# A change to a kernel

A Trainium2 kernel in raw Bass. Each change is traced through the code before it is run; then its result is given, and at the end why.

## The inputs

From the reference program:

~~~python
kernel_name = 'mk_decoder_postln_d1_seqx_r4_6f8ad3'
~~~

The reference program's inputs, by name, type and shape:

~~~text
x: float32 [1, 2048, 256]
ctx_1024: float32 [1, 1601, 256]
mask_Bx1x1xS2_bf1: bool [1, 1, 1, 1601]
L0_attn_qkv_w: float32 [768, 256]
L0_attn_proj_w: float32 [256, 256]
L0_attn_proj_b: float32 [256]
L0_attn_slopes: float32 [16]
L0_xattn_Wq: float32 [256, 256]
L0_xattn_Wk: float32 [256, 256]
L0_xattn_Wv: float32 [256, 256]
L0_xattn_Wo: float32 [256, 256]
L0_ffn_router_w: float32 [8, 256]
L0_ffn_w1: float32 [8, 1024, 256]
L0_ffn_b1: float32 [8, 1024]
L0_ffn_w2: float32 [8, 256, 1024]
L0_ffn_b2: float32 [8, 256]
~~~

## The kernel

This version passes the check below. Parts that the changes do not touch are left out, as marked.

~~~python
from contextlib import ExitStack
import concourse.bass as bass
from concourse import mybir
import numpy as np
ALU = mybir.AluOpType
ACT = mybir.ActivationFunctionType
AX = mybir.AxisListType
F32 = mybir.dt.float32
F32R = mybir.dt.float32r
BF16 = mybir.dt.bfloat16
U8 = mybir.dt.uint8
I32 = mybir.dt.int32
P = 128
N = 2048
C = 256
# ... lines 16 to 20 left out
TT = N // P
QB = 512
NQB = N // QB
E = 8
F = 1024
FT = F // P
SB = 256
HB2 = SB // P
# ... lines 29 to 34 stand in the diff
PB = FT // 2
PARTS = 3
MASK_ROW = 12
S0 = 13
HL = 2
BIAS_ROWS = 4
PAIR_ROWS = 3 * D
M_ROWS = BIAS_ROWS + PAIR_ROWS
S_ROWS = M_ROWS + HL
HALF = N // 2
# ... lines 45 to 47 left out
PRING = 12
XRING = CT * N // QB
SBANKS = 3
RSLOTS = 2
TABLE = N - P + HALF
XCH = 402
MASKED = -1.0e38
SCALE = float(D) ** -0.5
# ... lines 56 to 60 left out
class Plan:
# ... lines 62 to 69 left out
    def first(self, slot):
        return self.nm * slot // self.nb
    def fills(self, first, end, ahead, swap=0):
# ... lines 73 to 108 left out
    def shift_end(self, h):
        if isinstance(h, int) and h == 0:
            return self.nm + 1
        before = h - 1
# ... lines 113 to 115 left out
    def max_end(self, h):
        if isinstance(h, int) and h == 0:
            return self.nm
        before = h - 1
        items = self.head_items(before if isinstance(before, int) else 1)
        at = [i[0] == "max" and i[3] == 1 for i in items]
        return self.ring_before(before) + len(at) - at[::-1].index(True)
SELF = Plan(TT, QB, True)
CROSS = Plan(NXP // P, XCH, False)
def layer(nc, x, xT, ctxT, mask, wqkvT, wrotT, wpT, bp, slopes, xwqT, xwkT, xwvT, xwoT, rT, w1T, b1T, w2T, b2,
          cosT, sinT, constQ, constQX, constKL, constK0, ones3, ident, identb, dist, distT, sel, pick, out):
    with ExitStack() as ctx:
        def sb(name, shape, dt=F32):
            return ctx.enter_context(nc.sbuf_tensor(name, shape, dt))
        def ps(name, shape, dt=F32):
            return ctx.enter_context(nc.psum_tensor(name, shape, dt))
        def sem(name):
            return ctx.enter_context(nc.semaphore(name))
        X = sb("X", [P, TT, C])
        AT = sb("AT", [P, TT, C])
        XT = sb("XT", [P, CT, N])
# ... lines 137 to 139 left out
        rS = sb("rS", [P, CT, E])
        idf = sb("idf", [P, P])
        stats = sb("stats", [P, 2, 6])
        agg = sb("agg", [P, 2, 2])
        var = sb("var", [P, 2, 5])
# ... lines 145 to 152 stand in the diff
        VA = arena[:, 0:TT * C].rearrange("p (t c) -> p t c", c=C)
        VX = arena[:, TT * C:(TT + NXP // P) * C].rearrange("p (t c) -> p t c", c=C)
        CX = arena[:, (TT + NXP // P) * C:].rearrange("p (k n) -> p k n", k=CT)
        oper = sb("oper", [P, RING * (HALF + N)], F32R)
        QO = oper[:, 0:RING * HALF].rearrange("p (r n) -> p r n", r=RING)
        KO = oper[:, RING * HALF:].rearrange("p (r n) -> p r n", r=RING)
        flatX = X[:, :, :].rearrange("p t c -> p (t c)")
        cosS = flatX[:, 0:N]
        sinS = flatX[:, N:2 * N]
        late = sb("late", [P, PRING - XRING, QB])
        flatXT = XT[:, :, :].rearrange("p k n -> p (k n)")
        PT = [flatXT[:, i * QB:(i + 1) * QB] for i in range(XRING)] + [late[:, i, :] for i in range(PRING - XRING)]
        QF = late[:, 0:3, :]
        ATT = late[:, :, :].rearrange("p (b k) n -> p b k n", b=2)
        scratch = late[:, 3, :]
        VS = sb("VS", [P, RING, TT, 2 * D])
        DB = sb("DB", [P, RING, P])
        flatAT = AT[:, :, :].rearrange("p t c -> p (t c)")
        T1 = flatAT[:, 0:2 * QB].rearrange("p (b n) -> p b n", b=2)
        T2 = flatAT[:, 2 * QB:4 * QB].rearrange("p (b n) -> p b n", b=2)
        slopeF = flatAT[0:6 * H, 4 * QB:4 * QB + N]
# ... lines 174 to 177 left out
        base = sb("base", [P, TABLE])
# ... lines 179 to 181 left out
        OS = sb("OS", [P, QB])
# ... lines 183 to 189 left out
        rows = sb("rows", [65, N])
# ... lines 191 to 206 left out
        sb = persistent
        W1 = sb("W1", [P, 2, CT, F])
        W2 = sb("W2", [P, 2, FT, C])
        XS = sb("XS", [P, XSLOTS, HB2, C])
        XST = sb("XST", [P, 2, CT, SB])
        HID = sb("HID", [P, 2, FT, SB])
# ... lines 213 to 251 stand in the diff
        aggF = sb("aggF", [P, TT, 2])
        varF = sb("varF", [P, 6, TT])
        banks = ps("banks", [P, 8 * QB])
        B = [banks[:, i * QB:(i + 1) * QB] for i in range(8)]
        S = B[0:SBANKS]
        R = [banks[:, (SBANKS + 2 * i) * QB:(SBANKS + 2 * i + 2) * QB] for i in range(RSLOTS)]
        OA = B[7]
        O = B[6:8]
        qD = nc.dram_tensor("qD", [HL, C, N], F32).ap()
        kD = nc.dram_tensor("kD", [HL, C, N], F32).ap()
        qxD = nc.dram_tensor("qxD", [HL, C, N], F32).ap()
        kxD = nc.dram_tensor("kxD", [HL, C, NXP], F32).ap()
        slD = nc.dram_tensor("slD", [6 * H, N], F32).ap()
        negD = nc.dram_tensor("negD", [1, N], F32).ap()
# ... lines 266 to 303 left out
        s_xn = sem("stream_normed")
        s_grp = sem("group_variance_ready")
        s_gsd = sem("group_deviation_ready")
        s_gsc = sem("group_scales_ready")
# ... lines 308 to 317 stand in the diff
        s_own = sem("tile_experts_ready")
        s_w1 = [sem(f"first_weights_loaded{i}") for i in range(2)]
        s_w2 = [sem(f"second_weights_loaded{i}") for i in range(2)]
        s_xs = [sem(f"slot_rows_loaded{i}") for i in range(XSLOTS)]
        s_blank = sem("blank_rows_ready")
        s_xnd = sem("stream_rows_stored")
        s_hot = sem("slot_digits_spread")
        s_own1 = sem("slot_owners_ready")
        s_own2 = sem("slot_gates_ready")
        s_idx = sem("owner_rows_ready")
        s_gateS = sem("slot_gates_saved")
        s_gtv = sem("gate_values_spread")
# ... lines 330 to 515 left out
        def _(pool):
# ... lines 517 to 531 left out
            pool.iota(base[:, :], pattern=[[1, TABLE]], base=P - N, channel_multiplier=-1,
                      allow_small_or_imprecise_dtypes=True).then_inc(s_base, 1)
# ... lines 534 to 541 left out
            def attention(A, plan, V):
# ... lines 543 to 549 left out
                def table(h, c, piece):
                    lo, hi = cuts[piece], cuts[piece + 1]
                    dst = table0 if isinstance(h, int) and h == 0 else tables[c]
                    pool.tensor_tensor(dst[:, lo:hi], base[:, lo:hi], sl8[:, bass.ds(h, 1)].to_broadcast([P, hi - lo]),
                                       ALU.mult).then_inc(A.table, 1)
# ... lines 555 to 583 left out
                if alibi:
# ... lines 585 to 599 left out
                    pool.tensor_tensor(X[:, :, :], X[:, :, :], bpS[:, :].unsqueeze(1).to_broadcast([P, TT, C]), ALU.add).then_inc(s_xb, 1)
# ... lines 601 to 610 left out
            for r in range(RING):
                for g in range(2):
                    pool.tensor_scalar(QO[64 * g:64 * g + 1, r, :], base[64 * g:64 * g + 1, 0:HALF], 0.0, 1.0,
                                       ALU.mult, ALU.add).then_inc(s_qone, 1)
                    pool.wait_ge(s_qone, 2 * r + g + 1)
            pool.wait_ge(SA.pv, SELF.nb * H)
            attention(XA, CROSS, VX)
# ... lines 618 to 638 stand in the diff
                    pool.indirect_dma_start(XS[:, i % XSLOTS, j, :], None, xnD[:, :],
                                            bass.IndirectOffsetOnAxis(ap=owner[:, blk:blk + 1], axis=0)).then_inc(s_xs[i % XSLOTS], 16)
            pool.wait_ge(s_xnd, 16 * 2 * (TT + 1))
            pool.wait_ge(s_idx, 1)
            for i in range(XSLOTS):
                gather(i)
            for i in range(NTILES):
                if i + XSLOTS < NTILES:
                    pool.wait_ge(s_xst, i + 1)
                    gather(i + XSLOTS)
                for j in range(HB2):
# ... lines 650 to 653 left out
                    pool.indirect_dma_start(sumD[:, :], bass.IndirectOffsetOnAxis(ap=owner[:, blk:blk + 1], axis=0),
                                            YS[:, i % 2, j, :], None, compute_op=ALU.add).then_inc(s_add, 16)
        @block.tensor
        def _(pe):
            def prep(items, first):
                for n, (kind, half, c0, w) in enumerate(items):
                    i = first + n
# ... lines 661 to 664 left out
                    for k in range(CT):
                        mm = pe.matmul(B[2 * (i % 2)][:, 0:w], wt[:, k, off + half * P:off + (half + 1) * P],
                                       src[:, k, c0:c0 + w], start=(k == 0), stop=(k == CT - 1))
                    if kind in "qk":
                        for k in range(CT):
                            mm = pe.matmul(B[2 * (i % 2) + 1][:, 0:w], wrot[:, k, off + half * P:off + (half + 1) * P],
                                           src[:, k, c0:c0 + w], start=(k == 0), stop=(k == CT - 1))
                    mm.then_inc(s_prep, 1)
            def v_proj(src, wt, off, n, first):
                for t in range(n):
# ... lines 675 to 677 left out
                    for k in range(CT):
                        mm = pe.matmul(B[4 + i % 2][:, 0:C], src[:, k, t * P:(t + 1) * P], wt[:, k, off:off + C],
                                       start=(k == 0), stop=(k == CT - 1))
                    mm.then_inc(s_v, 1)
# ... lines 682 to 689 left out
            def attention(A, plan):
                alibi = A is SA
                nk, ch = plan.nk, plan.chunk
                def ring_item(item, pos, bank, h, c):
# ... lines 694 to 697 left out
                    if kind == "max":
# ... lines 699 to 703 left out
                        for n in range(2):
                            k0 = (2 * b + n) * ch
                            mm = pe.matmul(slot[:, n * QB:n * QB + ch], QO[64 * g:64 * g + M_ROWS, c2, col:col + P],
# ... lines 707 to 713 left out
                    else:
                        pe.wait_ge(A.saved, h + (1 + ahead))
                        for t in range(4):
                            mm = pe.transpose(slot[:, t * P:(t + 1) * P], OS[:, t * P:(t + 1) * P], idf[:, :])
# ... lines 718 to 738 left out
                def pv_batch(b, h, c):
# ... lines 740 to 742 left out
                    for n in range(4):
                        qb = plan.order(b)[n]
                        mm = pe.matmul(OA[32 * qb:32 * qb + 32, :], VS[:, c, b, :], PT[(c * plan.nu + 4 * b + n) % PRING],
                                       start=(b == 0), stop=(b + 1 == nk), skip_group_check=True)
                    mm.then_inc(A.pv, 1)
                def step(h, c, turn):
                    whole = isinstance(h, int)
                    first = whole and h == 0
# ... lines 751 to 787 left out
            def project_norm(call, A, plan, w):
                pe.wait_ge(A.freed, plan.ring_before(H) + 1)
                b0 = call * NG * CT
                def turn_heads(g):
                    if g:
                        pe.wait_ge(s_att, b0 + CT * g)
                    for k in range(CT):
                        for q in range(GT4):
                            mm = pe.transpose(B[k][:, q * P:(q + 1) * P], AT[:, GT4 * g + q, k * P:(k + 1) * P], idf[:, :])
                        mm.then_inc(s_tr, 1)
                def project(g):
# ... lines 799 to 801 left out
                    for q in range(GT4):
                        for k in range(CT):
                            mm = pe.matmul(B[2 + q // 2][:, q % 2 * C:(q % 2 + 1) * C], ATT[:, g % 2, k, q * P:(q + 1) * P],
                                           w[:, k, :], start=(k == 0), stop=(k == CT - 1), skip_group_check=True)
                        if q % 2:
                            mm.then_inc(s_pj, 1)
                def turn_stream(g):
# ... lines 809 to 811 left out
                    for k in range(CT):
                        for q in range(GT4):
                            mm = pe.transpose(B[4 + k][:, q * P:(q + 1) * P], X[:, GT4 * g + q, k * P:(k + 1) * P], idf[:, :])
                        mm.then_inc(s_xt, 1)
                def router(g):
                    pe.wait_ge(s_xts, b0 + CT * (g + 1))
                    for t in range(GT4 * g, GT4 * (g + 1)):
                        for k in range(CT):
                            mm = pe.matmul(B[7][:, t * E:(t + 1) * E], XT[:, k, t * P:(t + 1) * P], rS[:, k, :],
                                           start=(k == 0), stop=(k == CT - 1), skip_group_check=True)
                    if g + 1 == NG:
                        mm.then_inc(s_log, 1)
# ... lines 824 to 843 left out
            pe.wait_ge(s_xts, NG * CT)
            prep(PREP2, NPREP)
            pe.wait_ge(s_prepfree, NPREP + len(PREP2))
            pe.wait_ge(s_mrow, 16 * 2 * RING)
# ... lines 848 to 866 stand in the diff
            HB, OB = B[0:4], B[4:6]
            def transpose_tile(i):
                pe.wait_ge(s_xs[i % XSLOTS], 16 * HB2 * (i // XSLOTS + 1))
                if i >= 1:
                    pe.wait_ge(s_xss, i)
                for k in range(CT):
                    for j in range(HB2):
                        mm = pe.transpose(B[6][:, k * SB + j * P:k * SB + (j + 1) * P], XS[:, i % XSLOTS, j, k * P:(k + 1) * P], idf[:, :])
                mm.then_inc(s_xst, 1)
            def first_layer(i):
# ... lines 877 to 879 left out
                for n in range(PB):
                    if i >= 1:
                        pe.wait_ge(s_gelu, (i - 1) * PB + n + 1)
                    for q in range(2):
                        f = 2 * n + q
                        for k in range(CT):
                            mm = pe.matmul(HB[n][:, q * SB:(q + 1) * SB], W1[:, b, k, f * P:(f + 1) * P], XST[:, b, k, :],
                                           start=(k == 0), stop=(k == CT - 1), skip_group_check=True)
                    mm.then_inc(s_hid, 1)
            def second_layer(i):
# ... lines 890 to 892 left out
                for j in range(HB2):
                    if i >= 1:
                        pe.wait_ge(s_yrd, (i - 1) * HB2 + j + 1)
                    for f in range(FT):
                        mm = pe.matmul(OB[j][:, 0:C], HID[:, b, f, j * P:(j + 1) * P], W2[:, b, f, :],
                                       start=(f == 0), stop=(f == FT - 1))
                    mm.then_inc(s_moe, 1)
# ... lines 900 to 908 left out
        def _(act):
# ... lines 910 to 916 left out
            def v_save(V, n, first):
                for t in range(n):
                    i = first + t
                    act.wait_ge(s_v, i + 1)
                    act.activation(V[:, t, :], B[4 + i % 2][:, 0:C], ACT.Copy).then_inc(s_vs, 1)
            HB = B[0:4]
# ... lines 923 to 926 left out
            def attention(A, plan):
# ... lines 928 to 932 left out
                def step(h, c, turn):
                    first = isinstance(h, int) and h == 0
                    for u in range(plan.nu):
# ... lines 936 to 941 left out
                        act.activation(PT[(c * plan.nu + u) % PRING], S[(c * plan.nu + u) % SBANKS],
                                       ACT.Exp).then_inc(A.exps, 1)
# ... lines 944 to 950 left out
            def transposes(call):
                b0 = call * NG * CT
                def save_heads(g):
                    for k in range(CT):
# ... lines 955 to 957 left out
                        act.activation(ATT[:, g % 2, k, :], B[k][:, :], ACT.Copy).then_inc(s_att, 1)
                def save_stream(g):
                    for k in range(CT):
                        act.wait_ge(s_xt, b0 + CT * g + k + 1)
                        act.activation(XT[:, k, GT4 * g * P:GT4 * (g + 1) * P], B[4 + k][:, :], ACT.Copy).then_inc(s_xts, 1)
                save_heads(0)
                save_heads(1)
                for g in range(NG):
# ... lines 966 to 971 left out
                    for q in range(GT4):
                        act.activation(X[:, GT4 * g + q, :], X[:, GT4 * g + q, :], ACT.Identity, bias=varG[:, p, 5, q:q + 1],
                                       scale=varG[:, p, 4, q:q + 1]).then_inc(s_xn, 1)
                    if g >= 1:
                        save_stream(g - 1)
                save_stream(NG - 1)
            attention(SA, SELF)
            transposes(0)
# ... lines 980 to 987 stand in the diff
                    act.wait_ge(s_hid, (i - 1) * PB)
                act.activation(XST[:, i % 2, :, :].rearrange("p k n -> p (k n)"), B[6][:, 0:CT * SB], ACT.Copy).then_inc(s_xss, 1)
            def normalize(g):
                act.wait_ge(s_nF, g + 1)
                for t in range(4 * g, 4 * g + 4):
                    act.activation(X[:, t, :], AT[:, t, :], ACT.Identity, bias=varF[:, 5, t:t + 1],
                                   scale=varF[:, 4, t:t + 1]).then_inc(s_outn, 1)
            save_rows(0)
            for i in range(NTILES):
                b = i % 2
                act.wait_ge(s_w1[b], 32 * (i // 2 + 1))
                for n in range(PB):
# ... lines 1000 to 1002 left out
                    for q in range(2):
                        f = 2 * n + q
                        ins = act.activation(HID[:, b, f, :], HB[n][:, q * SB:(q + 1) * SB], ACT.Gelu, bias=b1E[:, b, f:f + 1])
                    ins.then_inc(s_gelu, 1)
                if i + 1 < NTILES:
                    save_rows(i + 1)
            for g in range(TT // 4):
                cols = slice(4 * g, 4 * g + 4)
# ... lines 1011 to 1016 left out
        def _(dve):
            links = {}
            def link(ins, s):
                links[s] = links.get(s, 0) + 1
                ins.then_inc(s, 1)
                dve.wait_ge(s, links[s])
            def prep(items, first):
                n = len(items)
                for s in range(n + 1):
                    if s < n:
                        i = first + s
                        kind, half, c0, w = items[s]
# ... lines 1029 to 1031 left out
                        if kind in "qk":
# ... lines 1033 to 1035 left out
                            ins = dve.tensor_tensor(T2[:, i % 2, 0:w], B[2 * (i % 2) + 1][:, 0:w], sinS[:, c0:c0 + w], ALU.mult)
                            ins.then_inc(s_prepfree, 1)
                            dve.wait_ge(s_prepfree, i + 1)
                            dve.tensor_tensor(QF[:, i % 3, 0:w], T1[:, i % 2, 0:w], T2[:, i % 2, 0:w], ALU.add).then_inc(s_q, 1)
                        else:
                            dve.tensor_scalar(QF[:, i % 3, 0:w], B[2 * (i % 2)][:, 0:w], SCALE if kind == "xq" else 1.0, None,
                                              ALU.mult).then_inc(s_prepfree, 1)
                            dve.wait_ge(s_prepfree, i + 1)
                            dve.sem_inc(s_q, 1)
                    if s >= 1:
                        i, w = first + s - 1, items[s - 1][3]
                        dve.wait_ge(s_hi, i + 1)
                        dve.tensor_tensor(parts[:, i % 3, 1, 0:w], QF[:, i % 3, 0:w], parts[:, i % 3, 0, 0:w].bitcast(F32),
                                          ALU.subtract).then_inc(s_lo, 1)
# ... lines 1050 to 1070 left out
            def attention(A, plan):
                alibi = A is SA
                ch = plan.chunk
                def ring_item(item, pos, bank, h, c):
# ... lines 1075 to 1083 left out
                    if kind == "max":
# ... lines 1085 to 1087 left out
                        elif not biased:
                            dve.tensor_reduce(CM[:, a, b:b + 1], slot, AX.X, ALU.max).then_inc(A.freed, 1)
                        else:
                            src = table0 if isinstance(h, int) and h + ahead == 0 else tables[(c + ahead) % RING]
                            at = x0 + N - P
                            dve.tensor_tensor_reduce(skip[bank % 2], slot, src[:, at:at + HALF], 1.0, -3.0e38,
                                                     ALU.add, ALU.max, CM[:, a, b:b + 1]).then_inc(A.freed, 1)
                        if edge == "last":
                            n = (h + ahead) * 2
                            dve.wait_ge(A.freed, pos + 1)
                            dve.tensor_reduce(NM[:, :], CM[:, :, :], AX.X, ALU.max, negate=True).then_inc(A.chain, 1)
# ... lines 1099 to 1101 left out
                            dve.tensor_tensor(SHW[:, TT:2 * TT].bitcast(F32R), NM[:, :], SHW[:, 0:TT], ALU.subtract).then_inc(A.cols, 1)
# ... lines 1103 to 1106 left out
                    else:
                        v = slot[:, 0:QB].rearrange("p (r q j) -> p r q j", r=4, q=4)
                        dve.reciprocal(RC[:, :, :, :], v[:, :, :, D:D + 1]).then_inc(A.sums, 1)
                        dve.wait_ge(A.sums, h + (1 + ahead))
                        dve.tensor_tensor(AT[:, :, bass.ds((h + ahead) * D, D)].rearrange("p (q r) d -> p r q d", r=4),
                                          v[:, :, :, 0:D], RC[:, :, :, :].to_broadcast([P, 4, 4, D]), ALU.mult).then_inc(A.freed, 1)
                def step(h, c, turn):
                    pos, bank, off = plan.ring_before(h), plan.static_before(h, c), 0
                    for b in range(plan.nb):
                        if alibi:
                            tile = S[(c * plan.nu + 4 * b) % SBANKS][:, b % 4 * P:(b % 4 + 1) * P]
                            dve.wait_ge(A.scores, plan.nu * h + (4 * b + 1))
                            dve.tensor_tensor(tile, tile, DB[:, c, :], ALU.add).then_inc(A.biased, 1)
# ... lines 1120 to 1129 left out
            def group_norms(call):
                for g in range(NG):
                    p = g % 2
                    for h in range(2):
                        t0 = GT4 * g + 2 * h
                        y = X[:, t0:t0 + 2, :].rearrange("p t c -> p (t c)")
                        dve.wait_ge(s_pj, (call * NG + g) * 2 + h + 1)
                        dve.tensor_tensor(y, B[2 + h][:, :], y, ALU.add).then_inc(s_pjr, 1)
                    dve.wait_ge(s_pjr, (call * NG + g + 1) * 2)
                    for q in range(GT4):
                        link(dve.bn_stats(statsG[:, q, :], X[:, GT4 * g + q, :]), s_ln)
                    for q in range(GT4):
                        link(dve.bn_aggr(aggG[:, p, q, :], statsG[:, q, :]), s_ln)
                    dve.tensor_scalar(varG[:, p, 0, :], aggG[:, p, :, 1], EPS, None, ALU.add).then_inc(s_grp, 1)
                    dve.wait_ge(s_gsd, call * NG + g + 1)
                    link(dve.reciprocal(varG[:, p, 2, :], varG[:, p, 1, :]), s_ln)
                    link(dve.tensor_tensor(varG[:, p, 3, :], varG[:, p, 2, :], varG[:, p, 2, :], ALU.mult), s_ln)
                    link(dve.tensor_tensor(varG[:, p, 3, :], varG[:, p, 3, :], varG[:, p, 0, :], ALU.mult), s_ln)
                    link(dve.tensor_scalar(varG[:, p, 3, :], varG[:, p, 3, :], -0.5, 1.5, ALU.mult, ALU.add), s_ln)
                    link(dve.tensor_tensor(varG[:, p, 4, :], varG[:, p, 2, :], varG[:, p, 3, :], ALU.mult), s_ln)
                    dve.scalar_tensor_tensor(out=varG[:, p, 5, :], in0=aggG[:, p, :, 0], scalar=-1.0, in1=varG[:, p, 4, :],
                                             op0=ALU.mult, op1=ALU.mult).then_inc(s_gsc, 1)
# ... lines 1152 to 1154 left out
            prep(PREP2, NPREP)
            attention(XA, CROSS)
            group_norms(1)
            gc = [0]
            def glink(ins):
# ... lines 1160 to 1248 stand in the diff
                    blk = i * HB2 + j
                    dve.wait_ge(s_moe, blk + 1)
                    if i == 0 or j == 0:
                        dve.wait_ge(s_w2[i % 2], 32 * (i // 2 + 1))
                    dve.tensor_tensor(YB[:, j, :], B[4 + j][:, 0:C], b2E[:, i % 2, :], ALU.add).then_inc(s_yrd, 1)
# ... lines 1254 to 1256 left out
                    dve.tensor_scalar(YS[:, i % 2, j, :], YB[:, j, :], gateS[:, blk:blk + 1], None, ALU.mult).then_inc(s_ysv, 1)
            def spread(g):
# ... lines 1259 to 1263 left out
                dve.tensor_scalar(varF[:, 0, 4 * g:4 * g + 4], aggF[:, 4 * g:4 * g + 4, 1], EPS, None, ALU.add).then_inc(s_varF, 1)
            def scales(g):
                c = slice(4 * g, 4 * g + 4)
                dve.wait_ge(s_sdF, g + 1)
                link(dve.reciprocal(varF[:, 2, c], varF[:, 1, c]), s_ln)
                link(dve.tensor_tensor(varF[:, 3, c], varF[:, 2, c], varF[:, 2, c], ALU.mult), s_ln)
                link(dve.tensor_tensor(varF[:, 3, c], varF[:, 3, c], varF[:, 0, c], ALU.mult), s_ln)
                link(dve.tensor_scalar(varF[:, 3, c], varF[:, 3, c], -0.5, 1.5, ALU.mult, ALU.add), s_ln)
                link(dve.tensor_tensor(varF[:, 4, c], varF[:, 2, c], varF[:, 3, c], ALU.mult), s_ln)
                dve.scalar_tensor_tensor(out=varF[:, 5, c], in0=aggF[:, c, 0], scalar=-1.0, in1=varF[:, 4, c],
                                         op0=ALU.mult, op1=ALU.mult).then_inc(s_nF, 1)
# ... lines 1275 to 1279 left out
def _tables():
# ... lines 1281 to 1289 left out
    hi, lo = pos // P * P, pos % P
# ... lines 1291 to 1339 left out
~~~

## The check

Each version is built for the chip and then run in the instruction-level simulator with its race detector on. The run must end, and the outputs must be finite and agree with the reference within bounds. A version can fail by a data race, a semaphore race, a deadlock, NaN or inf, wrong values, a read of memory that it has not written, or a refusal by the build. The simulator fills memory that was never written with NaN and refuses most reads of bytes that still belong to an earlier tile. The race detector takes semaphore waits and drains, with what follows from them, as order. Queue order serves between TensorE's matmuls and transposes, except in the row-tile case below; on another engine it does not order a compute instruction's write after an earlier compute instruction's read, whatever the distance. It also counts as data races, when nothing orders them, two engines on one PSUM bank and 32-partition quadrant, reads included; two matmuls from different row tiles of one tiling mode into one bank and quadrant; and two Pool instructions in which different Q7 cores both read or both write the same 16 partitions, the cores being counted from each operand's start partition. A wait on an engine's compute instruction covers its earlier compute instructions. Most reads of SBUF or PSUM bytes last written under another tensor's name are refused, padding included.

## Change 1, to the kernel above

~~~diff
--- before.py
+++ after.py
@@ -29,6 +29,7 @@
 NTILES = 2 * N // SB + E - 1
 NSLOT = NTILES * SB
 NBLK = NSLOT // P
+STEPS = N // SB
 ROWS = N + P
 XSLOTS = 4
 ROUND = 12582912.0
@@ -145,8 +146,6 @@
         statsG = sb("statsG", [P, GT4, 6])
         aggG = sb("aggG", [P, 2, GT4, 2])
         varG = sb("varG", [P, 2, 6, GT4])
-        G = sb("G", [P, TT, E])
-        top = sb("top", [P, TT, 1])
         persistent, sb = sb, lambda name, shape, dt=F32: attention_memory.enter_context(nc.sbuf_tensor(name, shape, dt))
         attention_memory = ExitStack()
         arena = sb("arena", [P, (TT + NXP // P) * C + CT * NXP])
@@ -213,39 +212,56 @@
         YB = sb("YB", [P, HB2, C])
         YS = sb("YS", [P, 2, HB2, C])
         b2E = sb("b2E", [P, 2, C])
-        L = sb("L", [P, TT, E])
-        rank = sb("rank", [P, TT, E])
-        cmp_ = sb("cmp", [P, TT, E])
-        beat = sb("beat", [P, TT, E])
-        before = sb("before", [P, 2, TT, E])
-        held = sb("held", [P, E])
-        lower = sb("lower", [P, P])
-        ones = sb("ones", [P, P])
-        steps = sb("steps", [P, E])
-        over = sb("over", [P, E, E])
-        tiles = sb("tiles", [P, E])
-        ends = sb("ends", [P, 2, E])
-        start = sb("start", [P, E])
-        place = sb("place", [P, TT, E])
-        chosen = sb("chosen", [P, 2, TT])
-        gate2 = sb("gate2", [P, 2, TT])
         count = sb("count", [1, NTILES])
         past = sb("past", [1, NTILES, E])
-        ownF = sb("ownF", [1, NTILES])
-        own = sb("own", [1, NTILES], I32)
-        blank = sb("blank", [P, C])
-        seatLo = sb("seatLo", [P, P])
-        seatHi = sb("seatHi", [P, NBLK])
-        tokens = sb("tokens", [P, TT])
-        spare = sb("spare", [P, 1])
+        eqs = sb("eqs", [P, 2, TT, E])
+        ranked = sb("ranked", [P, 2, TT, E])
+        S2 = sb("S2", [P, 2, TT, E])
+        rest = sb("rest", [P, TT, E])
+        peak = sb("peak", [P, 2, TT])
+        first = sb("first", [P, 2, TT])
+        held = sb("held", [P, TT, E], BF16)
+        fill = sb("fill", [P, P], BF16)
+        lowerF = sb("lowerF", [P, P])
+        lower = sb("lower", [P, P], BF16)
+        ones = sb("ones", [P, P])
+        onesB = sb("onesB", [P, P], BF16)
+        same = sb("same", [P, E])
+        laterF = sb("laterF", [P, TT, E])
+        later = sb("later", [P, TT + 1, E], BF16)
+        desc = sb("desc", [P, E])
+        steps = sb("steps", [P, STEPS])
+        over = sb("over", [P, E, STEPS])
+        tiles = sb("tiles", [P, E])
+        under = sb("under", [P, E, E])
+        shift_ = sb("shift_", [P, E, E])
+        start = sb("start", [P, E])
+        ends = sb("ends", [P, E])
+        place = sb("place", [P, TT, E])
+        picked = sb("picked", [P, 2, TT, E])
+        chosen = sb("chosen", [P, 2, TT])
         hi0 = sb("hi0", [P, 2, TT])
         hi1 = sb("hi1", [P, 2, TT])
         hi = sb("hi", [P, 2, TT])
         lo = sb("lo", [P, 2, TT])
-        OL = sb("OL", [P, 2 * TT, P])
-        OH = sb("OH", [P, 2 * TT, NBLK])
-        OV = sb("OV", [P, 2, 2 * TT, NBLK])
+        odds = sb("odds", [P, 4, TT])
+        gate = sb("gate", [P, 2, TT])
+        gateR = sb("gateR", [P, 2, TT])
+        gateP = sb("gateP", [P, 3, 2, TT], BF16)
+        partner = sb("partner", [P, NBLK])
         empty = sb("empty", [P, NBLK])
+        ownF = sb("ownF", [1, NTILES])
+        own = sb("own", [1, NTILES], I32)
+        blank = sb("blank", [P, C])
+        OL = flatXT[:, 0:TT * P].bitcast(BF16).rearrange("p (n s) -> p n s", s=P)
+        OH = flatXT[:, TT * P:TT * P + TT * NBLK].bitcast(BF16).rearrange("p (n b) -> p n b", b=NBLK)
+        OV = flatAT[:, 0:2 * TT * NBLK].bitcast(BF16).rearrange("p (n v b) -> p n v b", v=2, b=NBLK)
+        OG = flatAT[:, 2 * TT * NBLK:5 * TT * NBLK].bitcast(BF16).rearrange("p (n v b) -> p n v b", v=3, b=NBLK)
+        seatLo = sb("seatLo", [P, P])
+        seatHi = sb("seatHi", [P, NBLK])
+        turns = sb("turns", [P, TT])
+        lane = sb("lane", [P, 1])
+        spare = sb("spare", [P, 1])
         owner = sb("owner", [P, NBLK], I32)
         gateS = sb("gateS", [P, NBLK])
         statsF = sb("statsF", [P, TT, 6])
@@ -308,10 +324,14 @@
         s_xt = sem("stream_transposed")
         s_xts = sem("stream_transpose_saved")
         s_log = sem("logits_ready")
-        s_gl = sem("logits_saved")
         s_gc = sem("gate_chain")
+        s_odds = sem("gate_odds_ready")
+        s_same = sem("same_expert_table_ready")
+        s_seat = sem("slot_digits_ready")
+        s_lot = sem("second_choice_digits_spread")
+        s_sum = sem("tile_counts_ready")
+        s_tot = sem("tile_counts_saved")
         s_ge = sem("gate_exp")
-        s_g = sem("gates_ready")
         s_aux = sem("order_constants_ready")
         s_cnt = sem("held_counts_ready")
         s_order = sem("order_bases_ready")
@@ -618,21 +638,39 @@
             pool.wait_ge(s_tr, NG * CT + 1)
             pool.memset(blank[:, :], 0.0).then_inc(s_blank, 1)
             pool.memset(ones[:, :], 1.0).then_inc(s_aux, 1)
-            pool.iota(steps[:, :], pattern=[[SB, E]], base=0, channel_multiplier=0,
+            pool.iota(desc[:, :], pattern=[[-1, E]], base=E, channel_multiplier=0,
+                      allow_small_or_imprecise_dtypes=True).then_inc(s_aux, 1)
+            pool.wait_ge(s_aux, 2)
+            pool.affine_select(lowerF[:, :], ones[:, :], pattern=[[1, P]], compare_op=ALU.is_gt, fill=0.0,
+                               base=0, channel_multiplier=-1).then_inc(s_aux, 1)
+            pool.tensor_copy(onesB[:, :], ones[:, :]).then_inc(s_aux, 1)
+            pool.wait_ge(s_aux, 4)
+            pool.tensor_copy(lower[:, :], lowerF[:, :]).then_inc(s_aux, 1)
+            pool.iota(steps[:, :], pattern=[[SB, STEPS]], base=0, channel_multiplier=0,
                       allow_small_or_imprecise_dtypes=True).then_inc(s_aux, 1)
             pool.iota(count[:, :], pattern=[[1, NTILES]], base=0, channel_multiplier=0,
                       allow_small_or_imprecise_dtypes=True).then_inc(s_aux, 1)
-            pool.wait_ge(s_aux, 3)
-            pool.affine_select(lower[:, :], ones[:, :], pattern=[[1, P]], compare_op=ALU.is_gt, fill=0.0,
-                               base=0, channel_multiplier=-1).then_inc(s_aux, 1)
+            pool.affine_select(under[:, :, :], ones[:, 0:E * E].rearrange("p (e f) -> p e f", f=E), pattern=[[1, E], [-1, E]],
+                               compare_op=ALU.is_gt, fill=0.0, base=0, channel_multiplier=0).then_inc(s_aux, 1)
             pool.iota(seatLo[:, :], pattern=[[1, P]], base=1, channel_multiplier=0,
                       allow_small_or_imprecise_dtypes=True).then_inc(s_aux, 1)
             pool.iota(seatHi[:, :], pattern=[[1, NBLK]], base=0, channel_multiplier=0,
                       allow_small_or_imprecise_dtypes=True).then_inc(s_aux, 1)
-            pool.iota(tokens[:, :], pattern=[[P, TT]], base=1, channel_multiplier=1,
+            pool.iota(turns[:, :], pattern=[[1, TT]], base=0, channel_multiplier=0,
+                      allow_small_or_imprecise_dtypes=True).then_inc(s_aux, 1)
+            pool.iota(lane[:, :], pattern=[[1, 1]], base=1, channel_multiplier=1,
                       allow_small_or_imprecise_dtypes=True).then_inc(s_aux, 1)
             pool.iota(spare[:, :], pattern=[[1, 1]], base=N + 1, channel_multiplier=1,
                       allow_small_or_imprecise_dtypes=True).then_inc(s_aux, 1)
+            pool.wait_ge(s_same, 1)
+            pool.affine_select(laterF[:, :, :], same[:, :].unsqueeze(1).to_broadcast([P, TT, E]), pattern=[[E, TT], [1, E]],
+                               compare_op=ALU.is_gt, fill=0.0, base=0, channel_multiplier=-1).then_inc(s_aux, 1)
+            pool.tensor_copy(later[:, TT, :], same[:, :]).then_inc(s_aux, 1)
+            pool.wait_ge(s_aux, 15)
+            pool.tensor_copy(later[:, 0:TT, :], laterF[:, :, :]).then_inc(s_aux, 1)
+            pool.wait_ge(s_seat, 1)
+            pool.tensor_tensor(OL[:, TT:2 * TT, :], lo[:, 1, :].unsqueeze(2).to_broadcast([P, TT, P]),
+                               seatLo[:, :].unsqueeze(1).to_broadcast([P, TT, P]), ALU.is_equal).then_inc(s_lot, 1)
             def gather(i):
                 for j in range(HB2):
                     blk = i * HB2 + j
@@ -848,19 +886,29 @@
             pe.wait_ge(s_qone, 2 * RING)
             attention(XA, CROSS)
             project_norm(1, XA, CROSS, xwo)
-            pe.wait_ge(s_aux, 4)
+            pe.wait_ge(s_aux, 16)
             pe.wait_ge(s_cnt, 1)
-            pe.matmul(B[5][:, 0:E], lower[:, :], held[:, :], start=True, stop=True, skip_group_check=True)
-            pe.matmul(B[5][:, E:2 * E], ones[:, :], held[:, :], start=True, stop=True,
+            pe.matmul(B[6][:, 0:P], held[:, :, :].rearrange("p t e -> p (t e)"), onesB[:, :], start=True, stop=True,
+                      skip_group_check=True).then_inc(s_sum, 1)
+            pe.matmul(B[5][:, 0:TT * E], lower[:, :], held[:, :, :].rearrange("p t e -> p (t e)"), start=True, stop=False,
+                      skip_group_check=True)
+            pe.wait_ge(s_tot, 1)
+            pe.matmul(B[5][:, 0:TT * E], fill[:, :], later[:, 0:TT, :].rearrange("p t e -> p (t e)"), start=False, stop=True,
+                      skip_group_check=True)
+            pe.matmul(B[4][:, 0:E], fill[:, :], later[:, TT, :], start=True, stop=True,
                       skip_group_check=True).then_inc(s_order, 1)
             for n in range(2 * TT):
-                if n % 8 == 0:
-                    pe.wait_ge(s_hot, n // 8 + 1)
-                mm = pe.matmul(B[0][:, 0:NBLK], OL[:, n, :], OV[:, 0, n, :], start=(n == 0), stop=(n + 1 == 2 * TT))
+                if n == 0:
+                    pe.wait_ge(s_hot, 1)
+                elif n == TT:
+                    pe.wait_ge(s_lot, 1)
+                mm = pe.matmul(B[0][:, 0:2 * NBLK], OL[:, n, :], OV[:, n, :, :].rearrange("p v b -> p (v b)"),
+                               start=(n == 0), stop=(n + 1 == 2 * TT))
             mm.then_inc(s_own1, 1)
             pe.wait_ge(s_gtv, 1)
             for n in range(2 * TT):
-                mm = pe.matmul(B[1][:, 0:NBLK], OL[:, n, :], OV[:, 1, n, :], start=(n == 0), stop=(n + 1 == 2 * TT))
+                mm = pe.matmul(B[1][:, 0:3 * NBLK], OL[:, n, :], OG[:, n, :, :].rearrange("p v b -> p (v b)"),
+                               start=(n == 0), stop=(n + 1 == 2 * TT))
             mm.then_inc(s_own2, 1)
             pe.wait_ge(s_idx, 1)
             pe.wait_ge(s_gateS, 1)
@@ -980,8 +1028,8 @@
             prep(PREP2, NPREP)
             attention(XA, CROSS)
             transposes(1)
-            act.wait_ge(s_gc, 2)
-            act.activation(G[:, :, :], cmp_[:, :, :], ACT.Exp).then_inc(s_ge, 1)
+            act.wait_ge(s_odds, 1)
+            act.activation(odds[:, 1, :], odds[:, 0, :], ACT.Exp).then_inc(s_ge, 1)
             def save_rows(i):
                 act.wait_ge(s_xst, i + 1)
                 if i >= 2:
@@ -1160,89 +1208,79 @@
                 gc[0] += 1
                 ins.then_inc(s_gc, 1)
                 dve.wait_ge(s_gc, gc[0])
+            wide = [P, TT, E]
+            logits = B[7][:, 0:TT * E].rearrange("p (t e) -> p t e", e=E)
+            def best_of(values, c):
+                glink(dve.tensor_reduce(peak[:, c, :], values, AX.X, ALU.max))
+                glink(dve.tensor_tensor(eqs[:, c, :, :], values, peak[:, c, :].unsqueeze(2).to_broadcast(wide), ALU.is_equal))
+                glink(dve.tensor_tensor(ranked[:, c, :, :], eqs[:, c, :, :], desc[:, :].unsqueeze(1).to_broadcast(wide), ALU.mult))
+                glink(dve.tensor_reduce(first[:, c, :], ranked[:, c, :, :], AX.X, ALU.max))
+                glink(dve.tensor_tensor(S2[:, c, :, :], ranked[:, c, :, :], first[:, c, :].unsqueeze(2).to_broadcast(wide), ALU.is_equal))
+            dve.tensor_reduce(same[:, :], idf[:, :].rearrange("p (t e) -> p e t", e=E), AX.X, ALU.add).then_inc(s_same, 1)
             dve.wait_ge(s_log, 1)
-            dve.tensor_copy(L[:, :, :], B[7][:, 0:TT * E].rearrange("p (t e) -> p t e", e=E)).then_inc(s_gl, 1)
-            dve.wait_ge(s_gl, 1)
-            glink(dve.tensor_reduce(top[:, :, 0], L[:, :, :], AX.X, ALU.max))
-            glink(dve.tensor_tensor(cmp_[:, :, :], L[:, :, :], top[:, :, :].to_broadcast([P, TT, E]), ALU.subtract))
-            glink(dve.memset(rank[:, :, :], 0.0))
-            for j in range(E):
-                lj = L[:, :, j:j + 1]
-                if j + 1 < E:
-                    glink(dve.tensor_tensor(beat[:, :, j + 1:E], lj.to_broadcast([P, TT, E - 1 - j]), L[:, :, j + 1:E], ALU.is_ge))
-                glink(dve.tensor_tensor(beat[:, :, 0:j + 1], lj.to_broadcast([P, TT, j + 1]), L[:, :, 0:j + 1], ALU.is_gt))
-                glink(dve.tensor_tensor(rank[:, :, :], rank[:, :, :], beat[:, :, :], ALU.add))
-            glink(dve.tensor_scalar(rank[:, :, :], rank[:, :, :], 2.0, None, ALU.is_lt))
-            glink(dve.memset(before[:, 0, 0:1, :], 0.0))
-            glink(dve.tensor_copy(before[:, 0, 1:TT, :], rank[:, 0:TT - 1, :]))
-            side = 0
-            for d in (1, 2, 4, 8):
-                glink(dve.tensor_copy(before[:, 1 - side, 0:d, :], before[:, side, 0:d, :]))
-                glink(dve.tensor_tensor(before[:, 1 - side, d:TT, :], before[:, side, d:TT, :], before[:, side, 0:TT - d, :], ALU.add))
-                side = 1 - side
-            dve.tensor_tensor(held[:, :], before[:, side, TT - 1, :], rank[:, TT - 1, :], ALU.add).then_inc(s_cnt, 1)
-            dve.wait_ge(s_ge, 1)
-            glink(dve.tensor_tensor(G[:, :, :], G[:, :, :], rank[:, :, :], ALU.mult))
-            glink(dve.tensor_reduce(top[:, :, 0], G[:, :, :], AX.X, ALU.add))
-            glink(dve.reciprocal(top[:, :, :], top[:, :, :]))
-            dve.tensor_tensor(G[:, :, :], G[:, :, :], top[:, :, :].to_broadcast([P, TT, E]), ALU.mult).then_inc(s_g, 1)
-            dve.wait_ge(s_g, 1)
+            dve.wait_ge(s_aux, 2)
+            best_of(logits, 0)
+            glink(dve.scalar_tensor_tensor(out=rest[:, :, :], in0=S2[:, 0, :, :], scalar=-3.0e38, in1=logits, op0=ALU.mult, op1=ALU.add))
+            best_of(rest[:, :, :], 1)
+            dve.tensor_tensor(held[:, :, :], S2[:, 0, :, :], S2[:, 1, :, :], ALU.add).then_inc(s_cnt, 1)
+            dve.tensor_tensor(odds[:, 0, :], peak[:, 1, :], peak[:, 0, :], ALU.subtract).then_inc(s_odds, 1)
+            dve.wait_ge(s_sum, 1)
+            dve.tensor_copy(fill[:, :], B[6][:, 0:P]).then_inc(s_tot, 1)
+            dve.wait_ge(s_aux, 16)
             dve.wait_ge(s_order, 1)
-            dve.wait_ge(s_aux, 3)
-            glink(dve.tensor_copy(start[:, :], B[5][:, E:2 * E]))
-            glink(dve.tensor_tensor(over[:, :, :], start[:, :].unsqueeze(2).to_broadcast([P, E, E]),
-                                    steps[:, :].unsqueeze(1).to_broadcast([P, E, E]), ALU.is_gt))
+            glink(dve.tensor_tensor(over[:, :, :], B[4][:, 0:E].unsqueeze(2).to_broadcast([P, E, STEPS]),
+                                    steps[:, :].unsqueeze(1).to_broadcast([P, E, STEPS]), ALU.is_gt))
             glink(dve.tensor_reduce(tiles[:, :], over[:, :, :], AX.X, ALU.add))
-            glink(dve.tensor_copy(ends[:, 0, :], tiles[:, :]))
-            turn = 0
-            for d in (1, 2, 4):
-                glink(dve.tensor_copy(ends[:, 1 - turn, 0:d], ends[:, turn, 0:d]))
-                glink(dve.tensor_tensor(ends[:, 1 - turn, d:E], ends[:, turn, d:E], ends[:, turn, 0:E - d], ALU.add))
-                turn = 1 - turn
-            glink(dve.tensor_tensor(start[:, :], ends[:, turn, :], tiles[:, :], ALU.subtract))
-            glink(dve.tensor_scalar(start[:, :], start[:, :], float(SB), 1.0, ALU.mult, ALU.add))
-            glink(dve.tensor_tensor(start[:, :], B[5][:, 0:E], start[:, :], ALU.add))
-            glink(dve.tensor_tensor(place[:, :, :], before[:, side, :, :], start[:, :].unsqueeze(1).to_broadcast([P, TT, E]), ALU.add))
-            glink(dve.tensor_tensor(place[:, :, :], place[:, :, :], rank[:, :, :], ALU.mult))
-            glink(dve.tensor_reduce(chosen[:, 1, :], place[:, :, :], AX.X, ALU.max))
-            glink(dve.tensor_reduce(chosen[:, 0, :], place[:, :, :], AX.X, ALU.add))
-            glink(dve.tensor_tensor(chosen[:, 0, :], chosen[:, 0, :], chosen[:, 1, :], ALU.subtract))
-            glink(dve.tensor_tensor(past[:, :, :], count[:, :].unsqueeze(2).to_broadcast([1, NTILES, E]),
-                                    ends[0:1, turn, :].unsqueeze(1).to_broadcast([1, NTILES, E]), ALU.is_ge))
-            glink(dve.tensor_reduce(ownF[:, :], past[:, :, :], AX.X, ALU.add))
-            dve.tensor_scalar(own[:, :], ownF[:, :], float(E - 1), None, ALU.min).then_inc(s_own, 1)
-            dve.wait_ge(s_aux, 8)
+            glink(dve.tensor_tensor(shift_[:, :, :], under[:, :, :], tiles[:, :].unsqueeze(1).to_broadcast([P, E, E]), ALU.mult))
+            glink(dve.tensor_reduce(ends[:, :], shift_[:, :, :], AX.X, ALU.add))
+            glink(dve.tensor_scalar(start[:, :], ends[:, :], float(SB), 1.0, ALU.mult, ALU.add))
+            glink(dve.tensor_tensor(place[:, :, :], B[5][:, 0:TT * E].rearrange("p (t e) -> p t e", e=E),
+                                    start[:, :].unsqueeze(1).to_broadcast(wide), ALU.add))
+            glink(dve.tensor_tensor(picked[:, :, :, :], S2[:, :, :, :], place[:, :, :].unsqueeze(1).to_broadcast([P, 2, TT, E]), ALU.mult))
+            glink(dve.tensor_reduce(chosen[:, :, :], picked[:, :, :, :], AX.X, ALU.add))
             glink(dve.tensor_scalar(hi0[:, :, :], chosen[:, :, :], 1.0 / P, -(P // 2 + 0.5) / P, ALU.mult, ALU.add))
             glink(dve.tensor_scalar(hi1[:, :, :], hi0[:, :, :], ROUND, None, ALU.add))
             glink(dve.tensor_scalar(hi[:, :, :], hi1[:, :, :], -ROUND, None, ALU.add))
-            glink(dve.scalar_tensor_tensor(out=lo[:, :, :], in0=hi[:, :, :], scalar=-float(P), in1=chosen[:, :, :],
-                                           op0=ALU.mult, op1=ALU.add))
-            hiN = hi[:, :, :].rearrange("p k t -> p (k t)").unsqueeze(2)
-            loN = lo[:, :, :].rearrange("p k t -> p (k t)").unsqueeze(2)
-            for k in range(2):
-                own_, tok = slice(k * TT, (k + 1) * TT), tokens[:, :].unsqueeze(2).to_broadcast([P, TT, NBLK])
-                glink(dve.tensor_tensor(OH[:, own_, :], hiN[:, own_, :].to_broadcast([P, TT, NBLK]),
-                                        seatHi[:, :].unsqueeze(1).to_broadcast([P, TT, NBLK]), ALU.is_equal))
-                glink(dve.tensor_tensor(OV[:, 0, own_, :], OH[:, own_, :], tok, ALU.mult))
-                for q in range(2):
-                    eight = slice(k * TT + 8 * q, k * TT + 8 * q + 8)
-                    dve.tensor_tensor(OL[:, eight, :], loN[:, eight, :].to_broadcast([P, 8, P]),
-                                      seatLo[:, :].unsqueeze(1).to_broadcast([P, 8, P]), ALU.is_equal).then_inc(s_hot, 1)
-            glink(dve.tensor_tensor(beat[:, :, :], place[:, :, :], chosen[:, 1, :].unsqueeze(2).to_broadcast([P, TT, E]), ALU.is_equal))
-            glink(dve.tensor_tensor(beat[:, :, :], beat[:, :, :], G[:, :, :], ALU.mult))
-            glink(dve.tensor_reduce(gate2[:, 1, :], beat[:, :, :], AX.X, ALU.add))
-            glink(dve.tensor_tensor(beat[:, :, :], G[:, :, :], beat[:, :, :], ALU.subtract))
-            glink(dve.tensor_reduce(gate2[:, 0, :], beat[:, :, :], AX.X, ALU.add))
+            dve.scalar_tensor_tensor(out=lo[:, :, :], in0=hi[:, :, :], scalar=-float(P), in1=chosen[:, :, :],
+                                     op0=ALU.mult, op1=ALU.add).then_inc(s_seat, 1)
+            glink(dve.tensor_tensor(ends[:, :], ends[:, :], tiles[:, :], ALU.add))
+            glink(dve.tensor_tensor(past[:, :, :], count[:, :].unsqueeze(2).to_broadcast([1, NTILES, E]),
+                                    ends[0:1, :].unsqueeze(1).to_broadcast([1, NTILES, E]), ALU.is_ge))
+            glink(dve.tensor_reduce(ownF[:, :], past[:, :, :], AX.X, ALU.add))
+            dve.tensor_scalar(own[:, :], ownF[:, :], float(E - 1), None, ALU.min).then_inc(s_own, 1)
+            hiN = hi[:, :, :].rearrange("p k t -> p (k t)").unsqueeze(2).to_broadcast([P, 2 * TT, NBLK])
+            glink(dve.tensor_tensor(OH[:, :, :], hiN, seatHi[:, :].unsqueeze(1).to_broadcast([P, 2 * TT, NBLK]), ALU.is_equal))
+            dve.tensor_scalar(OV[:, :, 0, :], OH[:, :, :], lane[:, :], None, ALU.mult)
+            for c in range(2):
+                half = slice(c * TT, (c + 1) * TT)
+                dve.tensor_tensor(OV[:, half, 1, :], OH[:, half, :], turns[:, :].unsqueeze(2).to_broadcast([P, TT, NBLK]), ALU.mult)
+            dve.wait_ge(s_seat, 1)
+            dve.tensor_tensor(OL[:, 0:TT, :], lo[:, 0, :].unsqueeze(2).to_broadcast([P, TT, P]),
+                              seatLo[:, :].unsqueeze(1).to_broadcast([P, TT, P]), ALU.is_equal).then_inc(s_hot, 1)
+            dve.wait_ge(s_ge, 1)
+            glink(dve.tensor_scalar(odds[:, 2, :], odds[:, 1, :], 1.0, None, ALU.add))
+            glink(dve.reciprocal(gate[:, 0, :], odds[:, 2, :]))
+            glink(dve.tensor_tensor(gate[:, 1, :], odds[:, 1, :], gate[:, 0, :], ALU.mult))
+            glink(dve.tensor_copy(gateP[:, 0, :, :], gate[:, :, :]))
+            glink(dve.tensor_tensor(gateR[:, :, :], gate[:, :, :], gateP[:, 0, :, :], ALU.subtract))
+            glink(dve.tensor_copy(gateP[:, 1, :, :], gateR[:, :, :]))
+            glink(dve.tensor_tensor(gateP[:, 2, :, :], gateR[:, :, :], gateP[:, 1, :, :], ALU.subtract))
             dve.wait_ge(s_own1, 1)
             glink(dve.scalar_tensor_tensor(out=empty[:, :], in0=B[0][:, 0:NBLK], scalar=0.0,
                                            in1=spare[:, :].to_broadcast([P, NBLK]), op0=ALU.is_equal, op1=ALU.mult))
-            dve.scalar_tensor_tensor(out=owner[:, :], in0=B[0][:, 0:NBLK], scalar=-1.0, in1=empty[:, :],
-                                     op0=ALU.add, op1=ALU.add).then_inc(s_idx, 1)
-            dve.tensor_tensor(OV[:, 1, :, :], OH[:, :, :],
-                              gate2[:, :, :].rearrange("p k t -> p (k t)").unsqueeze(2).to_broadcast([P, 2 * TT, NBLK]),
-                              ALU.mult).then_inc(s_gtv, 1)
+            glink(dve.scalar_tensor_tensor(out=partner[:, :], in0=B[0][:, 0:NBLK], scalar=-1.0, in1=empty[:, :],
+                                           op0=ALU.add, op1=ALU.add))
+            dve.scalar_tensor_tensor(out=owner[:, :], in0=B[0][:, NBLK:2 * NBLK], scalar=float(P), in1=partner[:, :],
+                                     op0=ALU.mult, op1=ALU.add).then_inc(s_idx, 1)
+            for v in range(3):
+                ins = dve.tensor_tensor(OG[:, :, v, :], OH[:, :, :],
+                                        gateP[:, v, :, :].rearrange("p k t -> p (k t)").unsqueeze(2).to_broadcast([P, 2 * TT, NBLK]),
+                                        ALU.mult)
+            ins.then_inc(s_gtv, 1)
             dve.wait_ge(s_own2, 1)
-            dve.tensor_copy(gateS[:, :], B[1][:, 0:NBLK]).then_inc(s_gateS, 1)
+            glink(dve.tensor_copy(gateS[:, :], B[1][:, 0:NBLK]))
+            glink(dve.tensor_tensor(gateS[:, :], B[1][:, NBLK:2 * NBLK], gateS[:, :], ALU.add))
+            dve.tensor_tensor(gateS[:, :], B[1][:, 2 * NBLK:3 * NBLK], gateS[:, :], ALU.add).then_inc(s_gateS, 1)
             dve.wait_ge(s_gateS, 1)
             for i in range(NTILES):
                 for j in range(HB2):
~~~

### Trace

1. Hunks in order.
 - Constant `STEPS = N // SB` = 8. NTILES = 16+8-1 = 23, NBLK = 46.
 - `G` and `top` leave the persistent space.
 - The gating buffers in the memory reused after attention are replaced. `OL`, `OH` become bf16 views of `flatXT`; `OV`, `OG` become bf16 views of `flatAT`.
 - Semaphores: `s_gl`, `s_g` go; `s_odds`, `s_same`, `s_seat`, `s_lot`, `s_sum`, `s_tot` come.
 - Pool: constants rebuilt, `s_aux` rises to 16, and Pool writes the upper half of `OL`.
 - TensorE: counts in B[6], order in B[5], totals in B[4], owners in B[0], gates in B[1].
 - ScalarE: Exp on `odds`, one column set.
 - VectorE: the top-2 selection, slot placement, owner rows and gates are rewritten.

2. `s_aux` by hand. ones 1, desc 2, wait 2, lowerF 3, onesB 4, wait 4, lower 5, steps 6, count 7, under 8, seatLo 9, seatHi 10, turns 11, lane 12, spare 13, laterF 14, the `later[:, TT, :]` copy 15, wait 15, the last copy 16. VectorE's early wait for 2 can be met only by ones and desc, since Pool itself halts at 2. The waits for 16 on TensorE and VectorE cover every constant.

3. Can the new waits form a cycle? VectorE posts `s_same` before it waits on anything from Pool's later part. Pool then reaches 16. TensorE waits 16 and `s_cnt`, posts `s_sum`, and waits `s_tot`; VectorE posts `s_cnt`, `s_odds`, waits `s_sum`, posts `s_tot`, then waits `s_order`. TensorE posts `s_order` after `s_tot`. Pool waits `s_seat`, which follows `s_order`, and posts `s_lot`; TensorE needs that only at n == 16. ScalarE's `s_odds` wait stands after `transposes(1)`, on which VectorE's router input already depended. No cycle appears. Each new semaphore has a single increment, so no value is ambiguous.

4. View sizes. `OL`: 2048 fp32 words = 4096 bf16 = 32×128. `OH`: 736 words = 1472 bf16 = 32×46, ending at 2784 of 4096. `OV`: 1472 words = 2944 bf16 = 32×2×46. `OG`: words 1472 to 3680, 2208 words = 4416 bf16 = 32×3×46, inside AT's 4096. These are views of XT and AT themselves, so the name of the bytes stays the same. Large buffers leave the reused area, so space shrinks.

5. Are XT and AT free when overwritten? `OH` and `OL` writes follow `s_log`, posted on the last router matmul, the last reader of XT; the router itself waits `s_xts` for all ScalarE saves. Pool's write follows `s_seat`, itself after `s_log`. AT is read by TensorE's head transposes, earlier than the last `s_pj` that VectorE waited for. Any reload of AT for the final norm is in lines left out; the visible `s_add` traffic comes after `s_gateS`, hence after `OG` was read.

6. Memory reuse: the small buffers sit over attention memory, and their offsets move. Pool starts them at `s_tr` = NG*CT+1, when `late` (as `ATT`) is still read. The old code wrote its small buffers from the same gate, behind the same W1..b2E prefix. `count` now sits at the front of that region and `blank` a few KiB deeper. NXP and other constants in the left-out lines decide what lies beneath, so this cannot be closed fully. The attention operands proper are dead by that gate, since `project_norm` waits `A.freed` first. VectorE's `same` follows all of `group_norms(1)`, whose last `s_pj` covers all reads of `ATT` and `w`.

7. Order matrices. `lowerF` keeps m - k > 0, so column m sums earlier partitions. `same[p,e]` sums idf over t, giving p % 8 == e. `laterF` keeps 8t + e - p > 0; with p = 8t'+e this is t > t'. First trip t = 0: nothing is kept. Middle t = 8: tiles 0..7. Last t = 15: tiles 0..14. `later[:, TT, :]` sums all 16. `fill` row (t',e) holds a tile count of at most 128, exact in bf16. B[5] is the sum of both orders, opened by start=True and closed by the start=False matmul in the same bank; the group's `has_written` bits stay its own, since B[6] and B[4] are other banks.

8. `under` keeps e - f > 0, so `ends` is first the exclusive tile sum, `start` = 256*ends + 1, then `ends + tiles` is inclusive for `past`. A full expert of 2048 tokens exceeds steps 0..1792, giving 8 tiles; STEPS = 8 suffices.

9. Top-2. `desc` = 8..1, so ties go to the lowest expert. `S2` compares `ranked` with a maximum of at least 1, so unselected zeros never match. `rest` puts -3e38 at the winner, finite. `odds` = peak1 - peak0, gates 1/(1+x) and x/(1+x), equal to the normalized pair of the old form.

10. Digits. chosen 1 gives (1-64.5)/128, rounding to 0, lo = 1; chosen 128 gives 63.5/128, also 0, lo = 128; chosen 129 gives hi 1, lo 1. `seatLo` starts at 1. Owner = 128*turn + lane - 1, with lane 1..128 and turn 0..15 exact in bf16. Empty slots: lane sum 0, spare N+1+p, minus 1 gives N+p, below ROWS. Gates split into three bf16 terms and are added back from 3×46 = 138 columns, precise enough.

11. Bank ordering. B[4], B[5] were last read by ScalarE's `save_stream`, covered by the router's `s_xts` wait. B[6] was an attention slot, covered by `A.freed`. B[7] is read directly as `logits` after `s_log`, and the printed later code gives it no writer. While TensorE writes B[5], VectorE reads B[6]: different banks. B[0] is written again only after `s_idx`. The Trainium skill's PSUM page asks for guarding by bank × quadrant, which these waits do.

12. Operand legality. Each VectorE instruction has at most one tensor from PSUM: `rest` takes S2 and logits, `over` takes B[4] and steps, `partner` B[0] and empty. Pool touches only SBUF. `picked` uses three free dims, as the `AT` multiply in the head item does. Matmuls pair bf16 with bf16. Reductions write fp32, so a low-precision accumulation refusal has no target.

13. Unlinked VectorE neighbours: the `OV` writes read `OH`, linked before, and are disjoint; `OL` lower reads `lo` after `wait_ge(s_seat, 1)`; TensorE's `s_hot` wait covers the earlier `OV` writes. The three `OG` writes end in `s_gtv`. Pool's `OL` half is disjoint from VectorE's half. In-place `ends` and `gateS` are linked.

14. Names: the buffer `first` is shadowed only inside helpers by their own parameters or locals; removed `G`, `L`, `top` have no printed reader left.

15. Weighing: no fault was found. The riskiest new access is the bf16 reuse of XT and AT, closed for XT by `dve.wait_ge(s_log, 1)` and for AT by the `s_pj` wait in `group_norms`. What remains is the moved small buffers over attention memory, undecided by the printed lines, where a data race would be the likely form. The forecast is a pass.

Verdict before the run: it passes the check (chance of passing: 79 in 100).

### Result

The version was refused by the build.

~~~text
AssertionError: tensor_tensor on nc.gpsimd: is_equal with in0 dt.float32, in1 dt.float32 and out dt.bfloat16 has no Pool-engine datapath: with a floating-point out the Pool engine runs only pow, or add, subtract and mult on floating-point inputs (neuron-cc: NCC_IBIR766 "the Pool engine only supports pow/add/subtract/mult for float TensorTensor", or NCC_IXCG966 / NCC_IXCG083 when in0 is a 32- or 64-bit integer); use nc.vector.tensor_tensor
  line 1375, in kernel: layer(nc, **aps)
  line 535, in layer: @block.gpsimd
  line 672, in _: pool.tensor_tensor(OL[:, TT:2 * TT, :], lo[:, 1, :].unsqueeze(2).to_broadcast([P, TT, P]),
~~~

## Trying a fix

The message names a Pool `tensor_tensor` with `is_equal`, two float32 inputs and a bfloat16 output: with a floating-point output that engine runs only pow, or add, subtract and mult on floating-point inputs. The instruction is the change's new `pool.tensor_tensor(OL[:, TT:2 * TT, :], ...)`. There `lo` and `seatLo` are float32, and `OL` is the bf16 view of `flatXT`. The other printed Pool `tensor_tensor` calls use `mult` or `add`, so the slip stands once. The upper half of `OL` still has to be built and announced by `s_lot`, on which TensorE waits at `n == TT`. VectorE already runs the same compare for the lower half after `dve.wait_ge(s_seat, 1)`, so it can write the upper half next and post `s_lot`. Pool then needs no wait on `s_seat`.

~~~diff
--- before.py
+++ after.py
@@ -669,7 +669,4 @@
             pool.wait_ge(s_aux, 15)
             pool.tensor_copy(later[:, 0:TT, :], laterF[:, :, :]).then_inc(s_aux, 1)
-            pool.wait_ge(s_seat, 1)
-            pool.tensor_tensor(OL[:, TT:2 * TT, :], lo[:, 1, :].unsqueeze(2).to_broadcast([P, TT, P]),
-                               seatLo[:, :].unsqueeze(1).to_broadcast([P, TT, P]), ALU.is_equal).then_inc(s_lot, 1)
             def gather(i):
                 for j in range(HB2):
@@ -1258,4 +1255,6 @@
             dve.tensor_tensor(OL[:, 0:TT, :], lo[:, 0, :].unsqueeze(2).to_broadcast([P, TT, P]),
                               seatLo[:, :].unsqueeze(1).to_broadcast([P, TT, P]), ALU.is_equal).then_inc(s_hot, 1)
+            dve.tensor_tensor(OL[:, TT:2 * TT, :], lo[:, 1, :].unsqueeze(2).to_broadcast([P, TT, P]),
+                              seatLo[:, :].unsqueeze(1).to_broadcast([P, TT, P]), ALU.is_equal).then_inc(s_lot, 1)
             dve.wait_ge(s_ge, 1)
             glink(dve.tensor_scalar(odds[:, 2, :], odds[:, 1, :], 1.0, None, ALU.add))
~~~

The refused instruction leaves Pool, and VectorE issues the same compare with `lo` covered by `s_seat` and `seatLo` by the wait for 16 on `s_aux`. `s_lot` keeps one increment, and VectorE posts it before `s_own1` is awaited, so no cycle arises. Space is unchanged. The build stopped before the TensorE, ScalarE and VectorE blocks, so a second refusal may be hidden; the small buffers moved over attention memory remain the other risk. A pass is still the likelier outcome. Chance of passing: 76 in 100.

The patched version failed with a data race.

~~~text
RaceCondition: Single-core race (core 0)
WRITE(blank) without proper synchronization with prior op WRITE(late) which is Activation instruction #1986, but this WRITE is only synchronized with Activation instructions through #1985.
Prior Instruction I-13116 : ACT Activation wait:S[attention_transposed]>=9 out=[dt.float32@late_set:[[2048, 128], [1, 512]]] in=[dt.float32@banks_set:[[4096, 128], [1, 512]], 0, 1, 0] func=ActivationFunctionType.Copy  update:S[attention_transpose_saved]++1
Current Instruction I-2544 :  PL Memset wait:S[attention_transposed]>=9 out=[dt.float32@blank_set:[[256, 128], [1, 256]]] mode=Const constant=0  update:S[blank_rows_ready]++1
~~~

### A second try, on top of the first

The first fault is gone: the build went through, and a second fault that it hid shows. Pool's memset of `blank` and ScalarE's copy into `late` both wait for `s_tr` at 9, which is `NG * CT + 1`. That count lets `save_heads` begin writing `ATT`, a view of `late`, so it cannot also show that `late` is dead. Step 6 of the trace left this open. The change's new buffer list moved `blank` onto bytes of `late`; Pool's other small buffers moved too. Pool has to wait until the last `ATT` has been written and read. TensorE posts `s_pj` twice a group over two calls, 4 * `NG` in all, and its last increment follows the last read of `ATT` and `w`. One wait there guards every Pool constant, whatever its offset.

~~~diff
--- before.py
+++ after.py
@@ -636,5 +636,5 @@
             pool.wait_ge(SA.pv, SELF.nb * H)
             attention(XA, CROSS, VX)
-            pool.wait_ge(s_tr, NG * CT + 1)
+            pool.wait_ge(s_pj, 4 * NG)
             pool.memset(blank[:, :], 0.0).then_inc(s_blank, 1)
             pool.memset(ones[:, :], 1.0).then_inc(s_aux, 1)
~~~

The last `s_pj` increment covers TensorE's earlier work, and TensorE likely waits on `s_att` before each `project`, so the ScalarE writes into `late` come before Pool's memset. The count is the final one, so no later increment can race with it. In the printed lines, projection and `group_norms` need nothing from this part of Pool, hence no cycle. A consumer of `blank` in left-out lines, or another overlap behind this first report, is the remaining risk; a pass is likelier. Chance of passing: 77 in 100.

The patched version passed the check.

The run confirms that no refusal or race remains in this program, which was not run on a chip. The patch cures both faults. No run tested which Pool constants besides `blank` need the later start. It gives up Pool's share of `OL`, which the change wanted, and the overlap of all those constants with the last projections. The second forecast's reliance on an `s_att` wait is a marked guess at left-out lines.

## Why change 1 failed

The rule that decides the refusal comes from the build's own message, and it turns on the operator: another floating-point dtype for `OL` would fall under it too. The builder raises it while it traces `@block.gpsimd`, so semaphores and values play no part. Before the change VectorE alone made these comparisons.

The second fault falls under another rule. Buffers that take over released bytes need a wait or an explicit drain, or what follows from them, that covers the accesses to the earlier buffer on those bytes, writes as well as reads. A gate that also releases a writer of the earlier buffer cannot serve. From the start of the list after `b2E`, the printed shapes put `blank` 1581 fp32 words in before the change and 2973 words in after it, padding aside. The gate itself did not change. What protected the old `blank` was its place, since that version passed with the same wait.

On a chip. The build refuses this version, so no program exists and nothing reaches a chip.

The trace in hindsight. Step 12 failed. Its only word on Pool's operands is "Pool touches only SBUF", which settles the memory and says nothing of the operator. Steps 1, 3, 5 and 13 each met Pool's `OL` write or its `s_lot` increment, but only for its place in the order or the bytes it covers.

Step 6 leaned on "The old code wrote its small buffers from the same gate". That proves nothing for buffers whose offsets moved. The step named the right buffer, `late` as `ATT`, and rightly left the overlap open, and step 15 named a data race as the likely form. The second run bore that out, with a ScalarE write as the earlier access where the step spoke of reads. With an overlap it could not exclude, the step could have compared the gate with the last use of `ATT`: `s_pj` shows that use, and `s_tr` at NG*CT+1 does not.

Step 5 placed only the visible `s_add` traffic after `s_gateS`; the lines that issue the later reload of `AT` are left out.

To carry over. When a change moves an elementwise operation to Pool, check its ALU operator together with input and output dtypes, not only its memory: by this message a Pool `tensor_tensor` with floating-point output takes pow, or add, subtract and mult on floating-point inputs, and no `is_equal`. When a change moves buffers over reused memory, check each gate again against the last write and read of what now lies beneath.
